# A change to a kernel

A Trainium2 kernel in raw Bass. Each change is traced through the code before it is run; then its result is given, and at the end why.

## The inputs

From the reference program:

~~~python
kernel_name = 'mk_vit_tower_d1_tok_img2048_r4_af148f'
~~~

The reference program's inputs, by name, type and shape:

~~~text
x: float32 [8, 256, 64, 2]
L0_tok_log_dt: float32 [256]
L0_tok_log_w_real: float32 [256, 64]
L0_tok_w_imag: float32 [256, 64]
L0_attn_w_q: float32 [512, 2048]
L0_attn_w_k: float32 [512, 512]
L0_attn_w_v: float32 [512, 512]
L0_attn_w_o: float32 [2048, 512]
L0_ffn_select_weight: float32 [8, 512, 8]
L0_ffn_select_mean_diff: float32 [8, 512]
L0_ffn_imp_center: float32 [8]
L0_ffn_imp_slope: float32 [8]
L0_ffn_lora_update: float32 [8, 512, 8]
L0_ffn_lora_degen: float32 [8, 512, 8]
L0_ffn_bias_w: float32 [8, 512]
L0_ffn_debias_w: float32 [8, 512]
~~~

## The kernel

This version passes the check below. Parts that the changes do not touch are left out, as marked.

~~~python
from contextlib import ExitStack
import numpy as np
import concourse.bass as bass
from concourse import mybir
F32 = mybir.dt.float32
F32R = mybir.dt.float32r
I32 = mybir.dt.int32
ALU = mybir.AluOpType
ACT = mybir.ActivationFunctionType
AX = mybir.AxisListType
P = 128
NB = 8
S = 256
D = 512
NS = 64
NH, NKV, HD = 16, 4, 128
NG = NKV
# ... lines 18 to 24 stand in the diff
LE = 8
TYPES = 3
NQ = 16
QH8 = P // NQ
HALF_Q = NQ // 2
# ... lines 30 to 33 left out
ROUND = 1.5 * 2.0 ** 23
# ... lines 35 to 52 left out
NCK = KC + QH
# ... lines 54 to 61 left out
RUNS = [
    [(1, 2), (2, 5), (5, 6), (6, 7), (7, 8)],
    [(0, 1), (1, 6), (6, 7), (7, 8)],
    [(0, 1), (1, 6), (6, 7), (7, 8)],
    [(0, 1), (1, 2), (2, 3), (3, 7)],
]
def steps(engine, body):
    for g in range(NG):
        for lo, hi in RUNS[g]:
            if hi - lo == 1:
                body(g, lo, lo)
# ... lines 73 to 78 stand in the diff
    return g == 0 and at <= 4
def needs_ffn(g, at):
    return g == NG - 1 and at >= 2
def needs_norm2(g, at):
    return g == NG - 1 and at >= 1
# ... lines 84 to 89 stand in the diff
        def sem(name):
            return top.enter_context(nc.semaphore(name))
        def sb(name, shape, dt=F32, stack=top):
            return stack.enter_context(nc.sbuf_tensor(name, shape, dt))
        quad = top.enter_context(nc.psum_tensor("bank_quad", [P, 4, 512], F32))
        banks = [quad[:, k, :] for k in range(4)]
        pair = top.enter_context(nc.psum_tensor("bank_pair", [P, 2, 512], F32))
        banks += [pair[:, k, :] for k in range(2)]
        banks += [top.enter_context(nc.psum_tensor(f"bank{k}", [P, 512], F32)) for k in range(6, 8)]
# ... lines 99 to 103 left out
        wk = sb("w_hi", [P, KC, WC], F32R)
        wl = sb("w_lo", [P, KC, WC], F32R)
        raw = sb("raw", [P, 2, WC])
        cst = sb("cst", [P, C_ALL])
        cosT = cst[:, C_COS:C_COS + S]
        sinT = cst[:, C_SIN:C_SIN + S]
# ... lines 110 to 119 stand in the diff
        mixer = ExitStack()
        vtab = sb("vtab", [P, NQ, 2, 64], F32, mixer)
        vrot = sb("vrot", [P, NQ, 2, 64], F32, mixer)
# ... lines 123 to 137 left out
        bt = [sb(f"bt{k}", [P, 2, QH8, 64], F32, mixer) for k in range(2)]
        g1 = [sb(f"g1{k}", [P, 2, QH8, 64], F32, mixer) for k in range(2)]
# ... lines 140 to 145 stand in the diff
        small.close()
# ... lines 147 to 157 left out
        half = sb("half", [P, P], F32, scratch)
# ... lines 159 to 189 left out
        xt_h = sb("xt_hi", [P, NB, KC, S], F32R)
        xt_l = sb("xt_lo", [P, NB, KC, S], F32R)
        woh = sb("wo_hi", [P, QH, D], F32R)
        wol = sb("wo_lo", [P, QH, D], F32R)
        kq = sb("kq", [P, 1 + QH, S])
        kh = sb("kq_hi", [P, S + QH * P], F32R)
        kl = sb("kq_lo", [P, S + QH * P], F32R)
        sw = sb("swap", [P, 1 + QH, S])
# ... lines 198 to 204 stand in the diff
        otl = sb("ot_lo", [P, QH, S], F32R)
        norm_mem = sb("norm_mem", [P, 2 * TT * D])
        xn = norm_mem[:, 0:TT * D].rearrange("p (t d) -> p t d", t=TT)
        xnt = norm_mem[:, TT * D:2 * TT * D].rearrange("p (k s) -> p k s", k=KC)
        stats = sb("stats", [P, TT, 6])
# ... lines 210 to 216 stand in the diff
        def norm_set(m):
            return norm_sets[m - (2 * NB - 4)] if isinstance(m, int) and m > 2 * NB - 4 else norm_sets[0]
        pw = vtab[:].rearrange("p q r e -> p (q r e)")[:, 0:KC * FC].rearrange("p (k f) -> p k f", k=KC)
        left = [banks[6 + k][:, 0:4 * 64] for k in range(2)]
        left_c = [banks[6 + k][:, 4 * 64:5 * 64] for k in range(2)]
        def raw_slot(n):
            if n < NCK:
# ... lines 224 to 230 stand in the diff
            return raw[:, k, 0:width] if k < 2 else norm_mem[:, (k - 2) * WC:(k - 2) * WC + width]
        def dve_splits(n):
            return n >= NCK and n % NCK == KC - 1
        def wait_split(engine, n):
            by_dve = sum(dve_splits(m) for m in range(n + 1))
            engine.wait_ge(w_lo, n + 1 - by_dve)
            if by_dve:
                engine.wait_ge(w_lo_dve, by_dve)
        def raw_turn(n):
            return sum(raw_slot(m) == raw_slot(n) for m in range(n + 1))
        cst_in, par_in, mix_in, gate_in = sem("cst_in"), sem("par_in"), sem("mix_in"), sem("gate_in")
# ... lines 242 to 249 left out
        b_ready, edges, g1_ready, g2_ready, mixed, evac, xd_out = (
            sem("b_ready"), sem("b_edges"), sem("g1_ready"), sem("g2_ready"), sem("mixed_ready"), sem("evacuated"),
            [sem("xd_out0"), sem("xd_out1")])
        x_first, x_second, x_third, x_rest = sem("x_first"), sem("x_second"), sem("x_third"), sem("x_rest")
        pw_done, cw_mm, cw_done = sem("pw_done"), sem("cw_mm"), sem("cw_done")
        ln_st, ln_var, ln_pool, ln_rstd, xn_ready = (
            sem("ln_stats"), sem("ln_var"), sem("ln_pool"), sem("ln_rstd"), sem("xn_ready"))
        xt_ready, xt_hi, xt_lo = sem("xt_ready"), sem("xt_hi_done"), sem("xt_lo_done")
        proj, swapped, kq_cos, rot_sin, kq_rot, kq_hi, kq_lo = (
            sem("proj_ready"), sem("swapped"), sem("kq_cos"), sem("rot_sin"), sem("kq_rotated"), sem("kq_hi_done"),
            sem("kq_lo_done"))
# ... lines 261 to 267 stand in the diff
            sem("f_ready"), sem("f_read"), sem("gate_chain"), sem("gate_exp"), sem("m_ready"))
        xn_scaled, xn_added, x7_added = sem("xn_scaled"), sem("xn_added"), sem("last_xn_added")
# ... lines 270 to 275 stand in the diff
            engine.wait_ge(signal, value)
# ... lines 277 to 281 left out
        def _(sp):
            sp.dma_start(lg[:, 0, :], log_dt.rearrange("(hh h) -> hh h", hh=2).unsqueeze(1).to_broadcast(
                [2, NS, P])).then_inc(par_in, 16)
            sp.dma_start(wim[:], w_im).then_inc(wim_in, 16)
            sp.dma_start(cst[:], consts).then_inc(cst_in, 16)
            def load_raw(n):
                g, k = divmod(n, NCK)
                before = [m for m in range(n) if raw_slot(m) == raw_slot(n)]
                if before:
# ... lines 291 to 297 stand in the diff
            for hh in range(2):
                rows, cols = slice(hh * NS, (hh + 1) * NS), slice(hh * P, (hh + 1) * P)
                sp.dma_start(cre[rows].rearrange("p q e -> p (q e)"),
                             mix_c[0:NS, cols, :].rearrange("p h c -> p (h c)")).then_inc(mix_in, 16)
# ... lines 302 to 309 stand in the diff
            rows = x_dram.rearrange("(hh q m t) c (a j) -> q hh (t c a) m j", hh=2, q=NQ, t=2, j=64)
            with sp.Fori(0, NQ // 2) as it:
                for s in range(2):
                    sp.wait_ge(evac, it * 2 + (s + 1))
                    for hh in range(2):
                        sp.dma_start(rows[it * 2 + s, hh], st[s][:, hh, :, :]).then_inc(xd_out[s], 16)
            for s in range(2):
                sp.wait_ge(xd_out[s], 16 * 2 * (NQ // 2))
            tokens_in = x_dram.rearrange("(t p) c d -> p t c d", t=TT)
            sp.dma_start(x[:, :, 0, :], tokens_in[:, :, 0, :]).then_inc(x_first, 16)
            sp.dma_start(x[:, :, 1, :], tokens_in[:, :, 1, :]).then_inc(x_second, 16)
            sp.dma_start(x[:, :, 2, :], tokens_in[:, :, 2, :]).then_inc(x_third, 16)
            load_raw(KC)
# ... lines 323 to 330 stand in the diff
                    sp.dma_start(out[bb, t * P:(t + 1) * P, :], x[:, t, bb, :]).then_inc(stored, 16)
            for k, bb in enumerate((NB - 1, NB - 2)):
                for t in range(TT):
                    sp.wait_ge(out_ready, 2 * (NB - 2 + k) + t + 1)
                    sp.dma_start(out[bb, t * P:(t + 1) * P, :], x[:, t, bb, :]).then_inc(stored, 16)
            sp.wait_ge(stored, 16 * NB * TT)
        @block.gpsimd
        def _(pool):
            def split_lo(n):
# ... lines 340 to 346 stand in the diff
            def chunk(q, s):
# ... lines 348 to 377 left out
            second = slice(HALF_Q, NQ)
# ... lines 379 to 405 left out
            def rotate_sin(s, j):
                view, table, _, _ = rope_view(j)
# ... lines 408 to 442 left out
            def step(g, b, at):
# ... lines 444 to 485 left out
        def _(act):
# ... lines 487 to 493 stand in the diff
                split_hi(n)
# ... lines 495 to 575 left out
            nc.scalar.activation(cw[:], banks[7][:, 0:FC], ACT.Copy).then_inc(cw_done, 1)
            nc.scalar.activation(rinv[:, 0:1], cst[:, 0:1], ACT.Exp)
            def xt1(b):
                for q in range(2):
                    act.wait_ge(xt_ready, b * 2 + (q + 1))
                    nc.scalar.activation(xt_h[:, b, 2 * q:2 * q + 2, :].rearrange("p k s -> p (k s)"),
                                         banks[5 + q][:], ACT.Copy).then_inc(xt_hi, 1)
            def xt2(bb, first_bank=5):
                for q in range(2):
# ... lines 585 to 603 stand in the diff
                    act.wait_ge(kq_rot, s * 3 + (j + 1))
# ... lines 605 to 613 stand in the diff
            round_kq(0, (0,))
            split_hi(KC)
# ... lines 616 to 623 stand in the diff
                z = (mem or norm_set(NB + bb))["z"]
                nc.scalar.activation(z, z, ACT.Exp, scale=-1.0).then_inc(e_ready, 1)
            def mt_evac(bb):
                act.wait_ge(mt_ready, bb + 1)
                nc.scalar.activation(mt[:], banks[7][0:MC, 0:S], ACT.Copy).then_inc(mt_done, 1)
# ... lines 629 to 636 left out
            def round_probs(i):
# ... lines 638 to 652 stand in the diff
                    xt2(b - 2, 3)
                swap(i + 1, (1, 2))
# ... lines 655 to 658 left out
                if g < NG - 1 and at == NB - 2:
                    act.wait_ge(proj, (8 * (g + 1)) * 3)
                    for k in range(KC):
                        split_hi((g + 1) * NCK + k)
                if at == 0:
# ... lines 664 to 671 stand in the diff
            swap(1, (1,))
# ... lines 673 to 683 stand in the diff
            last = NG * NB - 1
# ... lines 685 to 691 stand in the diff
                for t in range(TT):
                    nc.scalar.activation(mem["xn"][:, t, :], mem["xn"][:, t, :], ACT.Copy,
# ... lines 694 to 696 left out
            for t in range(TT):
                act.wait_ge(xt_ready, 2 * (2 * NB - 1) + t + 1)
                nc.scalar.activation(xnt[:, :, t * P:(t + 1) * P], banks[3 + t][:].rearrange("p (k s) -> p k s", k=KC),
                                     ACT.Copy).then_inc(xt_hi, 1)
# ... lines 701 to 708 left out
        def _(dve):
# ... lines 710 to 740 left out
            def reduce_angles(k, src):
                step = ROUND / LE ** k
# ... lines 743 to 823 left out
            for lo, hi in ((1, TURN_AT), (TURN_AT, NQ // 2)):
# ... lines 825 to 830 left out
                with dve.Fori(lo, hi) as it:
                    for s in range(2):
                        dve.wait_ge(mixed, it * 2 + (s - 1))
# ... lines 834 to 844 stand in the diff
                v.tensor_tensor(row[:, 64:72], mean, mean, ALU.mult)
                v.tensor_tensor(row[:, 72:FC].rearrange("p (n h) -> p n h", n=NE), upd,
                                dbs[:, k, :].unsqueeze(2).to_broadcast([P, NE, HE]), ALU.mult).then_inc(pw_done, 1)
            dve.wait_ge(x_first, 16)
            def norm_stat(src, t):
                v.bn_stats(stats[:, t, :], src(t)).then_inc(ln_st, 1)
# ... lines 851 to 874 left out
            def xt_rest(b):
                for q in range(2):
                    dve.wait_ge(xt_hi, b * 2 + (q + 1))
# ... lines 878 to 886 stand in the diff
                view, _, _, _ = rope_view(j)
# ... lines 888 to 897 stand in the diff
# ... lines 898 to 900 left out
            def kq_rest(s, j):
                _, _, part, flat = rope_view(j)
                dve.wait_ge(kq_hi, s * 3 + (j + 1))
                v.tensor_tensor(flat(kl), part(kq), flat(kh).bitcast(F32), ALU.subtract).then_inc(kq_lo, 1)
# ... lines 905 to 953 left out
            def gates(bb, mem=None, tiles=TT):
# ... lines 955 to 957 left out
                one_minus, best, first = mem["one_minus"], mem["best"], mem["first"]
# ... lines 959 to 970 left out
                v.tensor_tensor(mm[:, :, 0:64].rearrange("p t (n h) -> p t n h", n=NE),
                                mem["gm"].rearrange("p t (n h) -> p t n h", n=NE),
                                onehot.unsqueeze(3).to_broadcast([P, tiles, NE, HE]), ALU.mult).then_inc(m_ready, 1)
                assert n[0] == GATE, n
            def finish(bb, in_banks=(5, 6), tiles=range(TT)):
                mem = norm_set(NB + bb)
                last_batch = isinstance(bb, int) and bb == NB - 1
                for t in tiles:
# ... lines 979 to 982 left out
# ... lines 983 to 995 stand in the diff
                        n = 2 * j + t
                        last = v.tensor_tensor_reduce(out=sm[:, j, cols], in0=banks[3 + j][:, cols], in1=m,
                                                      scale=-SCALE, scalar=3.0e38, op0=ALU.add, op1=ALU.min,
                                                      accum_out=mx[:, n:n + 1])
# ... lines 1000 to 1007 stand in the diff
                    v.reciprocal(rinv[:, 4 * k:4 * k + 4], rsum[:, 4 * k:4 * k + 4]).then_inc(r_ready, 1)
            def probs_rest(i):
                for j in range(3):
                    dve.wait_ge(pt_hi, i * 3 + (j + 1))
                    v.tensor_tensor(ptl[:, j, :], banks[5 + j][:], pth[:, j, :].bitcast(F32),
# ... lines 1013 to 1025 stand in the diff
                    xt_rest(b + 2)
                rope(i + 1, 1)
# ... lines 1028 to 1039 left out
                add_output(i - 1, (b - 1) if at else NB - 1, (0,))
# ... lines 1041 to 1056 stand in the diff
            rope(1, 1)
# ... lines 1058 to 1065 left out
            norm_apply(tokens(3), 3)
# ... lines 1067 to 1077 stand in the diff
            add_output(last - 1, NB - 2, (1,), 0)
            probs_rest(last)
            dve.wait_ge(x_added, 2 * last)
# ... lines 1081 to 1089 stand in the diff
            norm_stat(tokens(NB - 1), 0)
# ... lines 1091 to 1112 left out
        def _(pe):
            mmul = nc.tensor.matmul
            def split_product(dst, parts, start=True, stop=True):
                n = len(parts)
                for k, (lh, ll, rh, rl) in enumerate(parts):
                    mmul(dst, lh, rh, start=start and k == 0, stop=False, skip_group_check=True)
                    mmul(dst, ll, rh, start=False, stop=False, skip_group_check=True)
                    last = mmul(dst, lh, rl, start=False, stop=stop and k == n - 1, skip_group_check=True)
                return last
            def chunk(s):
                for m in range(QH8 // 2):
                    for k, (g, r) in enumerate(((g1, 0), (g1, 1), (g2, 0), (g2, 1))):
                        for t in range(2):
                            for hh in range(2):
                                rows = slice(hh * NS, (hh + 1) * NS)
# ... lines 1128 to 1162 left out
            def transpose_tokens(m, first_bank=5):
                normed = norm_set(m)["xn"]
                for q in range(2):
                    for k in range(2):
                        for t in range(TT):
                            col = (2 * q + k) * P
# ... lines 1169 to 1201 stand in the diff
                                start=k == 0, stop=k == KC - 1)
                return last
            def gate_product(bb, bank=0):
                gate_tile(0, bank)
                gate_tile(1, bank).then_inc(f_ready, 1)
# ... lines 1207 to 1219 left out
            def out_heads(t, bank, heads):
                parts = [(oth[:, h, t * P:(t + 1) * P], otl[:, h, t * P:(t + 1) * P], woh[:, h, :], wol[:, h, :])
                         for h in heads]
                return split_product(banks[bank][:], parts, start=heads[0] == 0, stop=heads[-1] == QH - 1)
            def out_product(i):
                for t in range(TT):
                    out_heads(t, 3 + t, range(QH)).then_inc(o_ready, 1)
# ... lines 1227 to 1232 left out
            first_tokens(0)
# ... lines 1234 to 1249 stand in the diff
                    if j == 0 and not (first or no_output):
# ... lines 1251 to 1255 left out
                    bank = banks[3 + j]
                    mmul(bank[:, 0:P], kq[:, 1 + j, 0:P], kq[:, 0, 0:P], start=True, stop=True, skip_group_check=True)
                    qs = slice(S + j * P, S + (j + 1) * P)
                    split_product(bank[:, P:3 * P], [(kh[:, qs], kl[:, qs], kh[:, 0:S], kl[:, 0:S])]).then_inc(s_ready, 1)
            def transpose_probs(i):
                for j in range(2):
                    pe.wait_ge(p_norm, i * 4 + (2 * j + 2))
                    for h in range(2):
                        for t in range(2):
                            last = nc.tensor.transpose(banks[5 + j][:, h * S + t * P:h * S + (t + 1) * P],
                                                       sm[:, 2 * j + h, t * P:(t + 1) * P], ident)
                    last.then_inc(tr_ready, 1)
# ... lines 1268 to 1279 stand in the diff
                                  start=False).then_inc(pv_ready, 1)
# ... lines 1281 to 1287 stand in the diff
                        transpose_tokens(b + 2)
                    if needs_finish(g, at):
                        pe.wait_ge(s_masked, i * 4 + 4)
                        update_product(b - 3)
                    if needs_ffn(g, at):
                        pe.wait_ge(xn_ready, b + (NB - 1))
                        pe.wait_ge(s_masked, i * 4 + 2)
# ... lines 1295 to 1300 stand in the diff
                        gate_product(b - 2)
                if g == 0 and at < NB - 1:
# ... lines 1303 to 1310 stand in the diff
                    pe.wait_ge(xt_lo, b * 2 + 6)
                transpose_probs(i)
                pe.wait_ge(s_masked, i * 4 + 4)
                pe.wait_ge(ot_lo, i * 2)
# ... lines 1315 to 1321 stand in the diff
                    pe.wait_ge(f_read, b - 1)
                attend(i)
                if needs_ffn(g, at):
                    update_rows(b - 2)
# ... lines 1326 to 1344 stand in the diff
            pe.wait_ge(ot_lo, last * 2 - 1)
# ... lines 1346 to 1356 left out
            pe.wait_ge(v_lo, last + 1)
# ... lines 1358 to 1364 stand in the diff
            out_heads(0, 3, (2, 3)).then_inc(o_ready, 1)
            out_heads(1, 4, range(QH)).then_inc(o_ready, 1)
# ... lines 1367 to 1397 left out
def kernel(x, L0_tok_log_dt, L0_tok_log_w_real, L0_tok_w_imag, L0_attn_w_q, L0_attn_w_k, L0_attn_w_v, L0_attn_w_o,
# ... lines 1399 to 1405 left out
    wq = a(L0_attn_w_q).reshape(KC, P, NG, QH * HD).transpose(2, 0, 1, 3)
    wk = a(L0_attn_w_k).reshape(KC, P, NG, HD).transpose(2, 0, 1, 3)
    wv = a(L0_attn_w_v).reshape(KC, P, NG, HD).transpose(2, 0, 1, 3)
    def chunks(w):
        return w.reshape(KC, P, -1).transpose(1, 0, 2)
    arrays = {
        "mix_c": by_row.reshape(P, S, NB),
        "mix_s": by_row[::-1].reshape(P, S, NB),
# ... lines 1414 to 1420 stand in the diff
                                  chunks(a(L0_ffn_lora_update).transpose(1, 0, 2))], axis=-1),
# ... lines 1422 to 1437 left out
~~~

## The check

Each version is built for the chip and then run in the instruction-level simulator with its race detector on. The run must end, and the outputs must be finite and agree with the reference within bounds. A version can fail by a data race, a semaphore race, a deadlock, NaN or inf, wrong values, a read of memory that it has not written, or a refusal by the build. The simulator fills memory that was never written with NaN and refuses most reads of bytes that still belong to an earlier tile.

## Change 1, to the kernel above

~~~diff
--- before.py
+++ after.py
@@ -18,7 +18,7 @@
 QH = NH // NKV
 KC = D // P
 TT = S // P
-WC = HD + HD + QH * HD
+WC = HD + 2 * HD + QH * HD
 NE, SE, HE = 8, 8, 8
 FC = NE * SE + NE + NE * HE
 MC = NE * HE + NE
@@ -73,6 +73,12 @@
             else:
                 with engine.Fori(lo, hi) as b:
                     body(g, b, lo)
+def w_width(g):
+    return WC if g % 2 == 0 else WC - 2 * HD
+def key_bank(g, b):
+    return 7 if g % 2 == 0 or (isinstance(b, int) and b == 0) else 0
+def step_after(g, b, at):
+    return (g, b + 1) if at < NB - 1 else (g + 1, 0)
 def needs_xt(g, at):
     return g == 0 and at <= 5
 def needs_norm1(g, at):
@@ -84,6 +90,7 @@
 def needs_finish(g, at):
     return g == NG - 1 and at >= 3
 def tower(nc, mix_c, mix_s, log_dt, log_wr, w_im, w_qkv, w_o, w_gate, w_gmul, w_upd, centers, slopes, consts, out):
+    v_dram = nc.dram_tensor("later_v", [NB, P, S], F32, kind="Internal").ap()
     x_dram = nc.dram_tensor("mixed", [S, NB, D], F32, kind="Internal").ap()
     top = ExitStack()
     with top:
@@ -110,10 +117,10 @@
         mask = cst[:, C_MASK:C_MASK + 2 * P]
         ident = cst[:, C_ID:C_ID + P]
         ones = cst[:, C_ONES:C_ONES + P]
-        fw = sb("fw", [P, KC, FC])
-        dw = sb("dw", [MC, D])
+        fw = raw[:, 0, 0:KC * FC].rearrange("p (k f) -> p k f", k=KC)
+        mt = raw[0:MC, 0, KC * FC:KC * FC + S]
+        dw = raw[0:MC, 1, 0:D]
         cw = sb("cw", [P, FC])
-        dbs = sb("dbs", [P, KC, NE])
         spare = sb("spare", [1, 9])
         ctr = sb("ctr", [P, NE])
         slp = sb("slp", [P, NE])
@@ -140,6 +147,8 @@
         g2 = [sb(f"g2{k}", [P, 2, QH8, 64], F32, mixer) for k in range(2)]
         st = [sb(f"st{k}", [P, 2, QH8 // 2, 64], F32, mixer) for k in range(2)]
         raw_more = sb("raw_more", [P, 2, WC], F32, mixer)
+        fw_mix = sb("fw_mix", [P, KC, FC], F32, mixer)
+        dbs = sb("dbs", [P, KC, NE], F32, mixer)
         small = ExitStack()
         ang = sb("ang", [P, TYPES, P, LE], F32, small)
         rnd = sb("rnd", [P, TYPES, P, LE], F32, small)
@@ -198,7 +207,7 @@
         sm = sb("sm", [P, QH, 3 * P])
         pth = sb("pt_hi", [P, 3, 512], F32R)
         ptl = sb("pt_lo", [P, 3, 512], F32R)
-        vt = sb("vt", [P, S])
+        v_next = sb("v_next", [P, TT, HD])
         vh = sb("v_hi", [P, TT, HD], F32R)
         vl = sb("v_lo", [P, TT, HD], F32R)
         oth = sb("ot_hi", [P, QH, S], F32R)
@@ -210,7 +219,6 @@
         mx = sb("mx", [P, 2 * QH])
         rsum = sb("rsum", [P, 2 * QH])
         rinv = sb("rinv", [P, 2 * QH])
-        mt = sb("mt", [MC, S])
         norm_sets = [carve(sb("norm_set", [P, SET])[:])] + late_sets
         norm_sets[0]["xn"] = xn
         late_fifth["mv"], late_fifth["rstd"] = norm_sets[0]["mv"], norm_sets[0]["rstd"]
@@ -224,7 +232,7 @@
                 return n % 2 + (4 if 2 <= n < KC else 0)
             return (n - NCK) % 4
         def raw_chunk(n):
-            width = WC if n % NCK < KC else D
+            width = w_width(n // NCK) if n % NCK < KC else D
             k = raw_slot(n)
             if k >= 4:
                 return raw_more[:, k - 4, 0:width]
@@ -261,7 +269,8 @@
         s_ready, s_masked, p_exp, r_ready, p_norm = (
             sem("scores_ready"), sem("scores_masked"), sem("p_exp"), sem("rinv_ready"), sem("p_norm"))
         tr_ready, pt_hi, pt_lo = sem("tr_ready"), sem("pt_hi_done"), sem("pt_lo_done")
-        vt_ready, v_hi, v_lo = sem("vt_ready"), sem("v_hi_done"), sem("v_lo_done")
+        v_ready, v_hi, v_lo = sem("v_ready"), sem("v_hi_done"), sem("v_lo_done")
+        v_next_done, v_stored, v_loaded, ffn_in = sem("v_next_done"), sem("v_stored"), sem("v_loaded"), sem("ffn_in")
         pv_ready, ot_hi, ot_lo = sem("pv_ready"), sem("ot_hi_done"), sem("ot_lo_done")
         o_ready, x_added = sem("o_ready"), sem("x_added")
         f_ready, f_read, gate, e_ready, m_ready = (
@@ -270,6 +279,8 @@
         mt_ready, mt_done, d_ready, out_ready, stored = (
             sem("mt_ready"), sem("mt_done"), sem("d_ready"), sem("out_ready"), sem("stored"))
         block = top.enter_context(nc.Block())
+        def v_of(half):
+            return banks[0].rearrange("p (t c) -> p t c", t=TT)[:, :, half * HD:(half + 1) * HD]
         def d_turn(bb):
             return 2 * NB - 3 - bb if isinstance(bb, int) and bb >= NB - 2 else bb
         def wait_apart(engine, signal, value, slot):
@@ -291,7 +302,7 @@
                     wait_split(sp, before[-1])
                 elif n >= NCK:
                     sp.wait_ge(xt_ready, 2 * NB)
-                src = w_qkv[g, k] if k < KC else w_o[g, k - KC]
+                src = w_qkv[g, k, :, 0:w_width(g)] if k < KC else w_o[g, k - KC]
                 sp.dma_start(raw_chunk(n), src).then_inc(raw_in[raw_slot(n)], 16)
             for n in range(KC):
                 load_raw(n)
@@ -302,8 +313,7 @@
                 for r in range(2):
                     sp.dma_start(cim[rows, :, r, :],
                                  mix_s[0:NS, cols, :].rearrange("p (q h) c -> p q (h c)", q=NQ)).then_inc(mix_in, 16)
-            sp.dma_start(fw[:], w_gate).then_inc(gate_in, 16)
-            sp.dma_start(dw[:], w_upd).then_inc(gate_in, 16)
+            sp.dma_start(fw_mix[:], w_gate).then_inc(gate_in, 16)
             sp.dma_start(dbs[:], w_gmul).then_inc(gate_in, 16)
             sp.dma_start(ctr[:], centers.unsqueeze(0).to_broadcast([P, NE])).then_inc(gate_in, 16)
             sp.dma_start(slp[:], slopes.unsqueeze(0).to_broadcast([P, NE])).then_inc(gate_in, 16)
@@ -323,8 +333,42 @@
             load_raw(KC + 1)
             for t in range(TT):
                 sp.dma_start(x[:, t, 3:NB, :], tokens_in[:, t, 3:NB, :]).then_inc(x_rest, 16)
-            for n in range(KC + 2, NCK * NG):
-                load_raw(n)
+            later = v_next[:].rearrange("p t d -> p (t d)")
+            def store_v(g, b):
+                sp.wait_ge(v_next_done, (g // 2) * NB + b + 1)
+                sp.dma_start(v_dram[b], later).then_inc(v_stored, 16)
+            def load_v(g, b):
+                sp.wait_ge(v_stored, 16 * (g // 2 + 1) * NB)
+                if b:
+                    sp.wait_ge(v_lo, g * NB + b)
+                sp.dma_start(later, v_dram[b]).then_inc(v_loaded, 16)
+            def load_ffn():
+                wait_split(sp, NCK * NG - QH)
+                sp.dma_start(fw[:], w_gate).then_inc(ffn_in, 16)
+                wait_split(sp, NCK * NG - QH + 1)
+                sp.dma_start(dw[:], w_upd).then_inc(ffn_in, 16)
+            store_v(0, 0)
+            for g in range(NG):
+                for n in range(g * NCK + KC + (0 if g else 2), (g + 1) * NCK):
+                    load_raw(n)
+                if g % 2 == 0:
+                    for b in range(0 if g else 1, 2):
+                        store_v(g, b)
+                else:
+                    load_v(g, 1)
+                    load_v(g, 2)
+                if g < NG - 1:
+                    for n in range((g + 1) * NCK, (g + 1) * NCK + KC):
+                        load_raw(n)
+                else:
+                    load_ffn()
+                if g % 2 == 0:
+                    for b in range(2, NB):
+                        store_v(g, b)
+                    load_v(g + 1, 0)
+                else:
+                    for b in range(3, NB):
+                        load_v(g, b)
             with sp.Fori(0, NB - 2) as bb:
                 for t in range(TT):
                     sp.wait_ge(out_ready, bb * 2 + (t + 1))
@@ -340,7 +384,7 @@
                 k = n % NCK
                 pool.wait_ge(w_hi, n + 1)
                 if k < KC:
-                    hi, lo = wk[:, k, :], wl[:, k, :]
+                    hi, lo = wk[:, k, 0:w_width(n // NCK)], wl[:, k, 0:w_width(n // NCK)]
                 else:
                     hi, lo = woh[:, k - KC, :], wol[:, k - KC, :]
                 nc.gpsimd.tensor_tensor(lo, raw_chunk(n), hi.bitcast(F32), ALU.subtract).then_inc(w_lo, 1)
@@ -487,7 +531,7 @@
             def split_hi(n):
                 k = n % NCK
                 act.wait_ge(raw_in[raw_slot(n)], 16 * raw_turn(n))
-                dst = wk[:, k, :] if k < KC else woh[:, k - KC, :]
+                dst = wk[:, k, 0:w_width(n // NCK)] if k < KC else woh[:, k - KC, :]
                 nc.scalar.activation(dst, raw_chunk(n), ACT.Copy).then_inc(w_hi, 1)
             nc.scalar.dma_start(lg[:, 1, :], log_wr).then_inc(par_in, 16)
             for n in range(2):
@@ -585,19 +629,15 @@
                     act.wait_ge(xt_ready, bb * 2 + (2 * NB + q + 1))
                     nc.scalar.activation(xnt[:, 2 * q:2 * q + 2, :].rearrange("p k s -> p (k s)"),
                                          banks[first_bank + q][:], ACT.Copy).then_inc(xt_hi, 1)
-            def swap(s, parts=range(3)):
+            def swap(s, parts=range(3), keys=7):
                 for j in parts:
                     view, _, _, _ = rope_view(j)
                     act.wait_ge(proj, s * 3 + (j + 1))
                     if j == 0 and (not isinstance(s, int) or s):
                         act.wait_ge(kq_rot, s * 3)
-                        act.wait_ge(vt_ready, s)
-                    src = banks[j][:, 0:S] if j == 0 else banks[j][:].rearrange("p (h s) -> p h s", h=2)
+                    src = banks[keys][:, 0:S] if j == 0 else banks[j][:].rearrange("p (h s) -> p h s", h=2)
                     nc.scalar.activation(view(sw)[0:64], src[64:128], ACT.Copy)
-                    last = nc.scalar.activation(view(sw)[64:128], src[0:64], ACT.Copy)
-                    if j == 0:
-                        last = nc.scalar.activation(vt[:], banks[0][:, S:2 * S], ACT.Copy)
-                    last.then_inc(swapped, 1)
+                    nc.scalar.activation(view(sw)[64:128], src[0:64], ACT.Copy).then_inc(swapped, 1)
             def round_kq(s, parts=range(3)):
                 for j in parts:
                     _, _, part, flat = rope_view(j)
@@ -605,9 +645,21 @@
                     if j == 0 and (not isinstance(s, int) or s):
                         act.wait_ge(s_ready, s * 4)
                     nc.scalar.activation(flat(kh), part(kq), ACT.Copy).then_inc(kq_hi, 1)
-            def round_v(s, bank=2):
-                act.wait_ge(vt_ready, s + 1)
-                nc.scalar.activation(vh[:].rearrange("p t d -> p (t d)"), banks[bank][:, 0:S], ACT.Copy).then_inc(v_hi, 1)
+            def round_v(g, b):
+                if g % 2 == 0:
+                    act.wait_ge(v_ready, b + ((g // 2) * NB + 1))
+                    nc.scalar.activation(vh[:], v_of(0), ACT.Copy).then_inc(v_hi, 1)
+                else:
+                    act.wait_ge(v_loaded, b * 16 + 16 * ((g // 2) * NB + 1))
+                    nc.scalar.activation(vh[:], v_next[:], ACT.Copy).then_inc(v_hi, 1)
+            def keep_next_v(g, b):
+                if g % 2 == 0:
+                    act.wait_ge(v_ready, b + ((g // 2) * NB + 1))
+                    if g or not isinstance(b, int) or b:
+                        act.wait_ge(v_stored, b * 16 + 16 * (g // 2) * NB)
+                    if g and isinstance(b, int) and b == 0:
+                        act.wait_ge(v_lo, g * NB)
+                    nc.scalar.activation(v_next[:], v_of(1), ACT.Copy).then_inc(v_next_done, 1)
             xt1(0)
             swap(0, range(2))
             xt1(1)
@@ -616,8 +668,9 @@
             swap(0, (2,))
             round_kq(0, (1,))
             split_hi(KC + 1)
-            round_v(0, 7)
             round_kq(0, (2,))
+            round_v(0, 0)
+            keep_next_v(0, 0)
             swap(1, (0,))
             def gate_exp(bb, mem=None):
                 act.wait_ge(gate, bb * GATE + GATE_Z)
@@ -638,15 +691,16 @@
                 for j in range(3):
                     act.wait_ge(tr_ready, i * 3 + (j + 1))
                     nc.scalar.activation(pth[:, j, :], banks[5 + j][:], ACT.Copy).then_inc(pt_hi, 1)
-            def round_attn(i):
+            def round_attn(i, first_bank=1):
                 for j in range(2):
                     act.wait_ge(pv_ready, i * 2 + (j + 1))
                     nc.scalar.activation(oth[:, 2 * j:2 * j + 2, :].rearrange("p h s -> p (h s)"),
-                                         banks[j][:], ACT.Copy).then_inc(ot_hi, 1)
+                                         banks[first_bank + j][:], ACT.Copy).then_inc(ot_hi, 1)
             def step(g, b, at):
                 i = b + 8 * g
+                after = step_after(g, b, at)
                 exponents(i)
-                swap(i + 1, (0,))
+                swap(i + 1, (0,), key_bank(*after))
                 if needs_xt(g, at):
                     xt1(b + 2)
                 if needs_ffn(g, at):
@@ -664,8 +718,9 @@
                     act.wait_ge(o_ready, 8 * g * 2)
                     for k in range(KC, NCK):
                         split_hi(g * NCK + k)
+                keep_next_v(*after)
                 round_attn(i)
-                round_v(i + 1)
+                round_v(*after)
                 if needs_ffn(g, at):
                     mt_evac(b - 2)
             exponents(0)
@@ -673,11 +728,12 @@
             xt1(2)
             round_kq(1, (0,))
             round_probs(0)
+            swap(1, (2,))
             round_kq(1, (1,))
-            swap(1, (2,))
             round_kq(1, (2,))
+            keep_next_v(0, 1)
             round_attn(0)
-            round_v(1)
+            round_v(0, 1)
             for k in range(KC + 2, NCK):
                 split_hi(k)
             steps(act, step)
@@ -685,7 +741,7 @@
             exponents(last)
             xt2(NB - 3, 3)
             round_probs(last)
-            round_attn(last)
+            round_attn(last, 0)
             def scale_normed(bb):
                 mem = norm_set(NB + bb)
                 act.wait_ge(gate, bb * GATE + GATE_KEEP)
@@ -834,11 +890,11 @@
                         grid_b(s, it * 2 + s, it * 2 + s)
                         grid_g(s, it * 2 + s)
                         sum_b(s, it * 2 + s)
-            dve.wait_ge(gate_in, 80)
+            dve.wait_ge(gate_in, 64)
             for k in range(KC):
-                sel = fw[:, k, 0:NE * SE].rearrange("p (n s) -> p n s", n=NE)
-                mean = fw[:, k, NE * SE:NE * SE + NE]
-                upd = fw[:, k, NE * SE + NE:FC].rearrange("p (n h) -> p n h", n=NE)
+                sel = fw_mix[:, k, 0:NE * SE].rearrange("p (n s) -> p n s", n=NE)
+                mean = fw_mix[:, k, NE * SE:NE * SE + NE]
+                upd = fw_mix[:, k, NE * SE + NE:FC].rearrange("p (n h) -> p n h", n=NE)
                 row = pw[:, k, 0:FC]
                 v.tensor_tensor(row[:, 0:64].rearrange("p (n s) -> p n s", n=NE), sel,
                                 mean.unsqueeze(2).to_broadcast([P, NE, SE]), ALU.mult)
@@ -878,9 +934,9 @@
                     v.tensor_tensor(xt_l[:, b, 2 * q:2 * q + 2, :].rearrange("p k s -> p (k s)"), banks[5 + q][:],
                                     xt_h[:, b, 2 * q:2 * q + 2, :].rearrange("p k s -> p (k s)").bitcast(F32),
                                     ALU.subtract).then_inc(xt_lo, 1)
-            def rope(s, j):
+            def rope(s, j, keys=7):
                 view, table, _, _ = rope_view(j)
-                src = banks[j][:, 0:S] if j == 0 else banks[j][:].rearrange("p (h s) -> p h s", h=2)
+                src = banks[keys][:, 0:S] if j == 0 else banks[j][:].rearrange("p (h s) -> p h s", h=2)
                 dve.wait_ge(swapped, s * 3 + (j + 1))
                 v.tensor_tensor(view(kq), src, table(cosT), ALU.mult).then_inc(kq_cos, 1)
             def rope_add(s, j):
@@ -888,10 +944,10 @@
                 dve.wait_ge(rot_sin, s * 3 + (j + 1))
                 dve.wait_ge(kq_cos, s * 3 + (j + 1))
                 v.tensor_tensor(view(kq), view(kq), view(sw), ALU.add).then_inc(kq_rot, 1)
-            def v_rest(s, bank=2):
+            def v_rest(g, s):
                 dve.wait_ge(v_hi, s + 1)
-                v.tensor_tensor(vl[:].rearrange("p t d -> p (t d)"), banks[bank][:, 0:S],
-                                vh[:].rearrange("p t d -> p (t d)").bitcast(F32), ALU.subtract).then_inc(v_lo, 1)
+                v.tensor_tensor(vl[:], v_of(0) if g % 2 == 0 else v_next[:], vh[:].bitcast(F32),
+                                ALU.subtract).then_inc(v_lo, 1)
             norm_stats(tokens(0), 0)
             norm_apply(tokens(0), 0)
             xt_rest(0)
@@ -983,13 +1039,13 @@
                     dve.wait_ge(d_ready, d_turn(bb) * 2 + (t + 1))
                     v.scalar_tensor_tensor(x[:, t, bb, :], banks[in_banks[t]][:], mem["best"][:, t:t + 1],
                                            x[:, t, bb, :], ALU.mult, ALU.add).then_inc(out_ready, 1)
-            def attn_rest(i, j):
+            def attn_rest(i, j, first_bank=1):
                 dve.wait_ge(ot_hi, i * 2 + (j + 1))
                 hs = slice(2 * j, 2 * j + 2)
-                v.tensor_tensor(otl[:, hs, :].rearrange("p h s -> p (h s)"), banks[j][:],
+                v.tensor_tensor(otl[:, hs, :].rearrange("p h s -> p (h s)"), banks[first_bank + j][:],
                                 oth[:, hs, :].rearrange("p h s -> p (h s)").bitcast(F32),
                                 ALU.subtract).then_inc(ot_lo, 1)
-            def masked_scores(i, first=False, with_v=True):
+            def masked_scores(i, first=False, v_group=None):
                 for j in range(QH):
                     wait_apart(dve, s_ready, i * 4 + (j + 1), j)
                     for t, cols, m in ((0, slice(0, P), mask[:, P:2 * P]), (1, slice(P, 3 * P), mask)):
@@ -1000,8 +1056,8 @@
                     last.then_inc(s_masked, 1)
                     if j == 1 and not first:
                         attn_rest(i - 1, 1)
-                if with_v:
-                    v_rest(i)
+                if v_group is not None:
+                    v_rest(v_group, i)
             def reciprocals(i, halves=range(2)):
                 for k in halves:
                     dve.wait_ge(p_exp, i * 4 + (2 * k + 2))
@@ -1013,13 +1069,13 @@
                                     ALU.subtract).then_inc(pt_lo, 1)
             def step(g, b, at):
                 i = b + 8 * g
-                masked_scores(i)
+                masked_scores(i, v_group=g)
                 if needs_norm1(g, at):
                     norm_stats(tokens(b + 3), b + 3)
                 if needs_ffn(g, at):
                     norm_apply(tokens(b - 2), b + (NB - 2), second=True)
                 reciprocals(i)
-                rope(i + 1, 0)
+                rope(i + 1, 0, key_bank(*step_after(g, b, at)))
                 if needs_finish(g, at):
                     finish(b - 3)
                 if needs_xt(g, at):
@@ -1041,16 +1097,17 @@
                 if g < NG - 1 and at == NB - 2:
                     n = (g + 1) * NCK + KC - 1
                     dve.wait_ge(w_hi, n + 1)
-                    v.tensor_tensor(wl[:, KC - 1, :], raw_chunk(n), wk[:, KC - 1, :].bitcast(F32),
+                    cols = slice(0, w_width(g + 1))
+                    v.tensor_tensor(wl[:, KC - 1, cols], raw_chunk(n), wk[:, KC - 1, cols].bitcast(F32),
                                     ALU.subtract).then_inc(w_lo_dve, 1)
                 add_output(i - 1, (b - 1) if at else NB - 1, (1,))
                 if needs_norm2(g, at):
                     wait_apart(dve, x_added, i * 2, 5)
                     norm_stats(tokens(b - 1), b + (NB - 1))
                 attn_rest(i, 0)
-            masked_scores(0, True, False)
+            masked_scores(0, True)
             reciprocals(0, (0,))
-            v_rest(0, 7)
+            v_rest(0, 0)
             norm_apply(tokens(2), 2)
             reciprocals(0, (1,))
             rope(1, 0)
@@ -1067,11 +1124,11 @@
             attn_rest(0, 0)
             steps(dve, step)
             last = NG * NB - 1
-            masked_scores(last, with_v=False)
+            masked_scores(last)
             reciprocals(last, (0,))
             norm_apply(tokens(NB - 3), 2 * NB - 3, second=True)
             reciprocals(last, (1,))
-            v_rest(last)
+            v_rest(NG - 1, last)
             add_output(last - 1, NB - 2, (0,), 0)
             dve.wait_ge(x_added, 2 * last - 1)
             norm_stat(tokens(NB - 2), 0)
@@ -1081,9 +1138,9 @@
             norm_stat(tokens(NB - 2), 1)
             norm_collect(2 * NB - 2)
             gate_read(NB - 3, 2)
-            attn_rest(last, 0)
+            attn_rest(last, 0, 0)
             norm_apply(tokens(NB - 2), 2 * NB - 2, second=True)
-            attn_rest(last, 1)
+            attn_rest(last, 1, 0)
             gate_scores(NB - 3)
             add_output(last, NB - 1, (0,))
             dve.wait_ge(x_added, 2 * last + 1)
@@ -1169,33 +1226,37 @@
                             last = nc.tensor.transpose(banks[first_bank + q][:, k * S + t * P:k * S + (t + 1) * P],
                                                        normed[:, t, col:col + P], ident)
                     last.then_inc(xt_ready, 1)
-            def w_parts(b, c):
-                cols = slice(c * HD, (c + 1) * HD)
+            def w_parts(b, first):
+                cols = slice(first, first + HD)
                 return [(wk[:, k, cols], wl[:, k, cols], xt_h[:, b, k, :], xt_l[:, b, k, :]) for k in range(KC)]
-            def project_kv(b):
-                split_product(banks[0][:, 0:S], w_parts(b, 0))
-                split_product(banks[0][:, S:2 * S], w_parts(b, 1)).then_inc(proj, 1)
-            def project_q(b, j):
+            def project_k(g, b):
+                split_product(banks[key_bank(g, b)][:, 0:S], w_parts(b, 0)).then_inc(proj, 1)
+            def project_q(g, b, j):
                 for h in range(2):
-                    last = split_product(banks[1 + j][:, h * S:(h + 1) * S], w_parts(b, 2 + 2 * j + h))
+                    last = split_product(banks[1 + j][:, h * S:(h + 1) * S], w_parts(b, w_width(g) - (QH - 2 * j - h) * HD))
                 last.then_inc(proj, 1)
-            def project(s, b, after_kv, before_last):
+            def project_v(g, b):
+                cols = slice(HD, 3 * HD)
+                for t in range(TT):
+                    rows = slice(t * P, (t + 1) * P)
+                    last = split_product(banks[0][:, t * 2 * HD:(t + 1) * 2 * HD],
+                                         [(xt_h[:, b, k, rows], xt_l[:, b, k, rows], wk[:, k, cols], wl[:, k, cols])
+                                          for k in range(KC)])
+                last.then_inc(v_ready, 1)
+            def project(s, g, b, after_k, before_last):
+                if g % 2:
+                    pe.wait_ge(v_next_done, (g // 2 + 1) * NB)
+                project_k(g, b)
+                after_k()
                 pe.wait_ge(ot_lo, s * 2 - 3)
-                project_kv(b)
-                after_kv()
+                project_q(g, b, 0)
                 pe.wait_ge(ot_lo, s * 2 - 2)
-                project_q(b, 0)
-                pe.wait_ge(v_lo, s)
                 before_last()
-                project_q(b, 1)
-            def turn_v(bank):
-                for t in range(TT):
-                    last = nc.tensor.transpose(banks[bank][:, t * P:(t + 1) * P], vt[:, t * P:(t + 1) * P], ident)
-                last.then_inc(vt_ready, 1)
-            def transpose_v(s):
-                pe.wait_ge(swapped, s * 3 + 3)
-                pe.wait_ge(kq_cos, s * 3 + 3)
-                turn_v(2)
+                project_q(g, b, 1)
+                if g % 2 == 0:
+                    pe.wait_ge(v_lo, s)
+                    pe.wait_ge(v_next_done, b + (g // 2) * NB)
+                    project_v(g, b)
             def gate_tile(t, bank):
                 for k in range(KC):
                     last = mmul(banks[bank][:, t * S:t * S + FC], xnt[:, k, t * P:(t + 1) * P], fw[:, k, :],
@@ -1234,16 +1295,16 @@
             keep_warm(1)
             wait_split(pe, KC - 1)
             pe.wait_ge(xt_lo, 2)
-            project_kv(0)
-            project_q(0, 0)
+            pe.wait_ge(cw_done, 1)
+            project_k(0, 0)
+            project_q(0, 0, 0)
             first_tokens(1)
-            pe.wait_ge(swapped, 1)
-            turn_v(7)
-            project_q(0, 1)
+            project_q(0, 0, 1)
+            project_v(0, 0)
             pe.wait_ge(xt_lo, 4)
             pe.wait_ge(swapped, 1)
             pe.wait_ge(kq_cos, 1)
-            project_kv(1)
+            project_k(0, 1)
             def scores(i, first=False, no_output=False):
                 pe.wait_ge(kq_lo, i * 3 + 2)
                 for j in range(QH):
@@ -1268,12 +1329,12 @@
                 for h in range(QH):
                     last = nc.tensor.transpose(banks[7][:, h * P:(h + 1) * P], sm[:, h, 2 * P:3 * P], ident)
                 last.then_inc(tr_ready, 1)
-            def attend(i):
+            def attend(i, first_bank=1):
                 pe.wait_ge(pt_lo, i * 3 + 3)
                 pe.wait_ge(v_lo, i + 1)
                 for j in range(2):
-                    split_product(banks[j][:], [(vh[:, 0, :], vl[:, 0, :], pth[:, j, :], ptl[:, j, :])], stop=False)
-                    second = banks[j][:].rearrange("p (h s) -> p h s", h=2)[:, :, P:S]
+                    split_product(banks[first_bank + j][:], [(vh[:, 0, :], vl[:, 0, :], pth[:, j, :], ptl[:, j, :])], stop=False)
+                    second = banks[first_bank + j][:].rearrange("p (h s) -> p h s", h=2)[:, :, P:S]
                     cols = slice(j * S, (j + 1) * S)
                     split_product(second, [(vh[:, 1, :], vl[:, 1, :], pth[:, 2, cols].rearrange("p (h s) -> p h s", h=2),
                                             ptl[:, 2, cols].rearrange("p (h s) -> p h s", h=2))],
@@ -1281,7 +1342,7 @@
             def step(g, b, at):
                 i = b + 8 * g
                 scores(i, no_output=g == 0 and at == 1)
-                def after_kv():
+                def after_k():
                     if needs_xt(g, at):
                         pe.wait_ge(xn_ready, b + 3)
                         pe.wait_ge(s_masked, i * 4 + 4)
@@ -1295,6 +1356,8 @@
                         transpose_tokens(b + (NB - 2), 3)
                 def before_last():
                     if needs_ffn(g, at):
+                        if at == 2:
+                            pe.wait_ge(ffn_in, 32)
                         pe.wait_ge(xt_hi, b * 2 + (2 * NB - 2))
                         pe.wait_ge(swapped, i * 3 + 4)
                         pe.wait_ge(kq_cos, i * 3 + 4)
@@ -1303,8 +1366,10 @@
                     pe.wait_ge(xt_lo, b * 2 + 4)
                 if at == NB - 1:
                     wait_split(pe, (g + 1) * NCK + KC - 1)
-                project(i + 1, (b + 1) if at < NB - 1 else 0, after_kv, before_last)
+                project(i + 1, *step_after(g, b, at), after_k, before_last)
                 pe.wait_ge(pt_lo, i * 3)
+                pe.wait_ge(swapped, i * 3 + 4)
+                pe.wait_ge(kq_cos, i * 3 + 4)
                 if needs_finish(g, at):
                     pe.wait_ge(out_ready, b * 2 - 4)
                 if needs_xt(g, at):
@@ -1315,7 +1380,6 @@
                 if at == 1:
                     wait_split(pe, g * NCK + NCK - 1)
                 out_product(i - 1)
-                transpose_v(i + 1)
                 pe.wait_ge(swapped, i * 3 + 6)
                 pe.wait_ge(kq_cos, i * 3 + 6)
                 if needs_ffn(g, at):
@@ -1326,19 +1390,22 @@
             scores(0, first=True)
             pe.wait_ge(kq_cos, 2)
             pe.wait_ge(swapped, 2)
-            project_q(1, 0)
+            project_q(0, 1, 0)
             pe.wait_ge(xn_ready, 3)
             pe.wait_ge(s_masked, 4)
             transpose_tokens(2)
-            project_q(1, 1)
+            project_q(0, 1, 1)
+            pe.wait_ge(v_lo, 1)
+            pe.wait_ge(v_next_done, 1)
+            project_v(0, 1)
             pe.wait_ge(xt_lo, 6)
-            pe.wait_ge(v_lo, 1)
+            pe.wait_ge(swapped, 4)
+            pe.wait_ge(kq_cos, 4)
             transpose_probs(0)
             keep_warm(1, 3)
-            pe.wait_ge(swapped, 5)
-            pe.wait_ge(kq_cos, 5)
+            pe.wait_ge(swapped, 6)
+            pe.wait_ge(kq_cos, 6)
             attend(0)
-            transpose_v(1)
             steps(pe, step)
             last = NG * NB - 1
             scores(last)
@@ -1358,7 +1425,7 @@
             pe.wait_ge(xt_hi, 2 * (2 * NB - 2))
             gate_product(NB - 3, 2)
             pe.wait_ge(x_added, 2 * last)
-            attend(last)
+            attend(last, 0)
             pe.wait_ge(ot_lo, 2 * last + 1)
             out_heads(0, 3, (0, 1))
             pe.wait_ge(ot_lo, 2 * last + 2)
@@ -1414,7 +1481,9 @@
         "log_dt": a(L0_tok_log_dt),
         "log_wr": a(L0_tok_log_w_real).reshape(2, P, NS).transpose(0, 2, 1).reshape(P, P),
         "w_im": a(L0_tok_w_imag).reshape(2, P, NS).transpose(0, 2, 1).reshape(P, P),
-        "w_qkv": np.concatenate([wk, wv, wq], axis=-1),
+        "w_qkv": np.stack([np.concatenate([wk[g], wv[g], wv[g + 1], wq[g]] if g % 2 == 0 else
+                                          [wk[g], wq[g], np.zeros_like(wv[g]), np.zeros_like(wv[g])], axis=-1)
+                           for g in range(NG)]),
         "w_o": a(L0_attn_w_o).reshape(NG, QH, HD, D),
         "w_gate": np.concatenate([chunks(a(L0_ffn_select_weight).transpose(1, 0, 2)),
                                   chunks(a(L0_ffn_select_mean_diff).T),
~~~

### Trace

1. Hunks in order.
- WC 768 to 896. New `w_width` (896 even g, 640 odd), `key_bank`, `step_after`.
- `v_dram` added. `fw`, `mt`, `dw` become views of `raw`. `fw_mix` and `dbs` sit in `mixer`. `vt` goes and `v_next` comes.
- Semaphores: `vt_ready` out; `v_ready`, `v_next_done`, `v_stored`, `v_loaded`, `ffn_in` in.
- SP queue: `store_v`, `load_v` and `load_ffn` are woven between `load_raw` calls.
- Pool and ACT splits take widths; `swap` reads the key bank; `round_v` is rewritten and `keep_next_v` is new; `round_attn` uses banks 1 and 2.
- DVE: `gate_in` 64, `rope` keys, `v_rest`, `attn_rest` banks, sliced `wl`.
- PE: keys in bank 7 or 0, queries in banks 1 and 2, both V halves in bank 0 from `project_v`; `transpose_v` removed; attend in banks 1 and 2, last one in 0 and 1.
- Host: `w_qkv` repacked per group.

2. Views of `raw`. FC = 64+8+64 = 136, so `fw` takes columns 0 to 543 and `mt` 544 to 799 of 896; `dw` takes 512 of slot 1. In `norm_mem`, slot 3 ends at 1792 of 2048. All fit. For g=3, n=28 uses slot 0 and n=29 slot 1. `load_ffn` waits `wait_split(sp, 28)` and then 29, the last readers of those slots, so the overwrite is ordered.

3. Space. Permanent bytes per partition out: 2176+2048+128+1024+1024 = 6400. In: 1024 for `v_next`, 4096 for the two weight tiles, 1024 for `raw`, together 6144. The permanent part shrinks by 256. `mixer` gains 1024+2176+128 = 3328, and the total there cannot be formed from the printed lines.

4. Weight columns. Even g: k at 0, v at 128, next v at 256, q from 384. `w_width(g) - (QH - 2*j - h)*HD` gives 896-512 = 384 for j=h=0. Odd g gives 640-512 = 128, which matches `[wk, wq, 0, 0]`. `w_qkv[g, k, :, 0:w_width(g)]` cuts the zeros. Consistent.

5. Bank 0 and `project_v`. Output for t covers t*256 to t*256+255, both halves; `v_of(half)` selects 128 columns per t. Could s=1 overwrite V of s=0 under a reader? `pe.wait_ge(v_lo, 1)` covers DVE and, through `v_hi`, ACT's rounding; `pe.wait_ge(v_next_done, 1)` covers the second reader. Closed.

6. Bank 7. `project_k(0, 0)` follows `pe.wait_ge(cw_done, 1)`. `project_k(0, 1)` waits `swapped` 1 and `kq_cos` 1. Step i writes keys after `attend(i-1)` waited `pt_lo` (i-1)*3+3, so the probability readers of bank 7 have ended. The third transpose of step i waits `swapped` i*3+4 and `kq_cos` i*3+4, after the key reads. Ordered.

7. Banks 1 and 2. `project_q` for s follows `ot_lo` s*2-3 and s*2-2, which are both halves of attention s-2. `attend(i)` follows `swapped` and `kq_cos` i*3+6, the last query reads. Ordered.

8. Prologue on the ACT and SP queues. `keep_next_v(0, 0)` needs `v_ready` 1 from `project_v(0, 0)`, and sets `v_next_done` 1. SP's `store_v(0, 0)` waits for 1 and raises `v_stored` to 16. SP then issues `load_raw(6)` and `load_raw(7)`, whose earlier slot holders are n=4 and n=5; ACT's `split_hi(KC)` and `split_hi(KC + 1)` stand before `keep_next_v(0, 0)`. `keep_next_v(0, 1)` waits `v_stored` 16, and `store_v(0, 1)` raises it to 32. This part runs.

9. SP after `store_v(0, 1)`. The g=0 branch runs `for n in range((g + 1) * NCK, (g + 1) * NCK + KC): load_raw(n)`, which is n = 8, 9, 10, 11, and only afterwards `for b in range(2, NB): store_v(g, b)`. Slots are `(n - NCK) % 4` = 0, 1, 2, 3. For n=8, `before[-1]` is 6; for n=9 it is 7; both splits come in ACT's prologue. For n=10, slot 2 has no earlier user: n=0..7 use slots 0, 1, 4, 5, and 8 and 9 use 0 and 1. So the `elif n >= NCK: sp.wait_ge(xt_ready, 2 * NB)` branch applies, and SP stands at `xt_ready` >= 16.

10. When does `xt_ready` reach 16? `transpose_tokens` raises it once per q, so twice per token block. Blocks 0, 1, 2 are done in the prologue. Step `at` does b+2 for `at <= 5`, so block 7, which gives 16, comes in PE step 5 of group 0. Can steps 2, 3 and 4 finish while SP waits?

11. ACT step b=1 runs `keep_next_v(0, 2)`, which waits `v_stored` 2*16 = 32. Stores 0 and 1 supply it. `v_next_done` becomes 3. ACT step b=2, first trip of `Fori(2, 5)`, runs `keep_next_v(0, 3)`: `act.wait_ge(v_stored, b * 16 + 16 * (g // 2) * NB)` = 48. The third increment of 16 comes only from `store_v(0, 2)`, queued behind `load_raw(10)`. No other engine stores to `v_dram` in the printed code.

12. Can PE reach step 5 with ACT held there? In ACT's step, `keep_next_v(*after)` precedes `round_attn(i)`. So `round_attn(2)` does not run, `ot_hi` stays at 4, and `ot_lo` stays at 4. PE may enter step 3, where `after_k` can transpose block 5 and bring `xt_ready` to 12. `project` with s=4 then waits `ot_lo` 4*2-3 = 5. PE stops there. Blocks 6 and 7 are never transposed.

13. The cycle closes: SP waits `xt_ready` 16 from PE; PE waits `ot_lo` 5 from DVE; DVE's half waits `ot_hi` 5 from ACT; ACT waits `v_stored` 48 from SP. Is the order within SP's queue a possible escape? The calls are plain waits and DMA starts in one instruction stream, and a wait sits on the issuing sequencer before dispatch, as the Trainium skill's DMA page says. The later store cannot be issued past it.

14. Remaining places. For g=2, loads 24 to 27 have earlier slot users, so the `xt_ready` branch does not apply. `load_v` waits `v_stored` 128 or 256 and `v_lo` g*NB+b, so the single `v_next` is reread safely. `dve.wait_ge(gate_in, 64)` matches four DMAs: `fw_mix`, `dbs`, `ctr`, `slp`. None is reached before the cycle except the last, which holds.

15. Weighing. No earlier race shows in the printed prologue, and the permanent space falls. The four-engine cycle needs no particular timing: it is met in group 0 at ACT's b=2 step on every schedule. The forecast is a deadlock, with a build refusal from the unseen `mixer` total as the small alternative.

Verdict before the run: it deadlocks (chance of passing: 4 in 100).

### Result

The version was refused by the build.

~~~text
AssertionError: a register-held lhsT / LDWEIGHTS address is not supported with float32r operands
  line 1369, in step: project(i + 1, *step_after(g, b, at), after_k, before_last)
  line 1259, in project: project_v(g, b)
  line 1242, in project_v: last = split_product(banks[0][:, t * 2 * HD:(t + 1) * 2 * HD],
  line 1175, in split_product: mmul(dst, lh, rh, start=start and k == 0, stop=False, skip_group_check=True)
~~~

## Trying a fix

The build refuses a float32r `lhsT` at a register-held address. `project_v` makes `xt_h[:, b, k, rows]` stationary; inside `Fori`, `step_after` hands it `b + 1` in a register. Before, only fixed weight slices were stationary. In groups 0 and 2 PE needs a Python `b`; unrolling there keeps `at`, the sums and space, unlike a staging copy. Two faults lie behind it. Steps 9 to 13 hold: `load_raw(10)` waits `xt_ready` 16 while ACT needs `store_v(0, 2)`. Stores 0 to 5 must precede those loads, and the loads must precede store 6 or 7. Also, `proj` 24 and 72 precede `project_v(g, 7)`, so ACT's next weight splits can overwrite `wk` while it is read; they need `v_ready` 8 and 16.

~~~diff
--- before.py
+++ after.py
@@ -66,9 +66,10 @@
     [(0, 1), (1, 2), (2, 3), (3, 7)],
 ]
-def steps(engine, body):
+def steps(engine, body, static=False):
     for g in range(NG):
         for lo, hi in RUNS[g]:
-            if hi - lo == 1:
-                body(g, lo, lo)
+            if hi - lo == 1 or (static and g % 2 == 0):
+                for b in range(lo, hi):
+                    body(g, b, lo)
             else:
                 with engine.Fori(lo, hi) as b:
@@ -353,5 +354,5 @@
                     load_raw(n)
                 if g % 2 == 0:
-                    for b in range(0 if g else 1, 2):
+                    for b in range(0 if g else 1, 6):
                         store_v(g, b)
                 else:
@@ -364,5 +365,5 @@
                     load_ffn()
                 if g % 2 == 0:
-                    for b in range(2, NB):
+                    for b in range(6, NB):
                         store_v(g, b)
                     load_v(g + 1, 0)
@@ -713,4 +714,6 @@
                 if g < NG - 1 and at == NB - 2:
                     act.wait_ge(proj, (8 * (g + 1)) * 3)
+                    if g % 2 == 0:
+                        act.wait_ge(v_ready, (g // 2 + 1) * NB)
                     for k in range(KC):
                         split_hi((g + 1) * NCK + k)
@@ -1407,5 +1410,5 @@
             pe.wait_ge(kq_cos, 6)
             attend(0)
-            steps(pe, step)
+            steps(pe, step, True)
             last = NG * NB - 1
             scores(last)
~~~

Every `project_v` now has a fixed `b`. Stores 0 to 5 let PE reach step 5 and `xt_ready` 16; the loads then serve ACT's step 6 before store 6 is needed. The new `v_ready` wait needs only `v_lo` and `v_next_done` 7, both set off by ACT's step 5. No tile is added. The risk is more PE instructions, and left-out Pool lines or aliases of `raw`; a pass is likelier than not. Chance of passing: 72 in 100.

The patched version passed the check.

The pass is the check's, not a chip's, and it speaks for the patch as a whole, for no hunk alone. It cures the refusal, giving up PE's even-group loops and earlier loads. "Steps 9 to 13 hold": 12 and 13 miscount. "Only fixed weight slices" fits projections alone. Printed waits require only stores 0 to 4 first, and store 6 may precede the loads; store 7 must follow them. The `v_ready` wait is a surplus guess: `round_probs(i)`, whose call can only stand in the left-out lines before those splits, already waits for `tr_ready` from transposes that PE issues after `project_v`.

## Why change 1 failed

The deciding rule is the builder's own and comes from the message: the stationary operand of a float32r matmul needs an address fixed when the kernel is built. Before the change `w_parts` put `wk[:, k, cols]` in the stationary place, at a static address, and the loop-indexed `xt_h[:, b, k, :]` in the moving place. `project_k` and `project_q` still do so.

On a chip. The build refuses this version, so no program exists and nothing reaches a chip.

The trace in hindsight. Step 5 read `project_v` for banks and waits only, and step 4 read the columns. Neither asked whether the token tile may be a stationary float32r operand when b comes from `Fori(2, 5)`. Comparing its tuple with `w_parts` shows the swap, and `step_after(g, b, at)` with `RUNS[0]` shows the register. The builder's exact rule appears only in the message.

The cycle of steps 9 to 13 was not run. By the printed waits it appears real, but a build refusal comes before it. Step 12 miscounts it: DVE stops at `attn_rest(2, 0)`, waiting for `ot_hi` 5, so `s_masked` stays at 12. PE then stops in step 3, at the latest at `pe.wait_ge(s_masked, i * 4 + 4)`, which is 16, with `xt_ready` at 10, not 12. Step 13 repeats the slip: PE does not get as far as its wait for `ot_lo` 5.

The patched version does not have this cycle: stores 2 to 5 now stand before `load_raw(10)`, so they no longer wait for `xt_ready` 16.

To carry over. When a change gives a float32r matmul a new `lhsT` or a new index into it, check whether its address is held in a register, for example through a hardware-loop variable: the builder refuses a register-held address there, while the same index stood in the moving operand of the passing kernel.
